# Three-product float32r split for the final low-rank product of h, with setup buffers and unit buffers sharing SBUF space

A Trainium2 kernel in raw Bass, reviewed for correctness before it was run.

## The reference

~~~python
import numpy as np
import jax
import jax.numpy as jnp
def _softmax(x, axis=-1):
    return jax.nn.softmax(x, axis=axis)
def _gelu(x):
    return jax.nn.gelu(x, approximate=True)
def _silu(x):
    return jax.nn.silu(x)
def _sigmoid(x):
    return jax.nn.sigmoid(x)
def _layernorm(x, axis=-1, eps=1e-05):
    m = jnp.mean(x, axis=axis, keepdims=True)
    v = jnp.var(x, axis=axis, keepdims=True)
    return (x - m) / jnp.sqrt(v + eps)
def _scatter_add(tgt, idx, src, axis=0):
    return tgt.at[idx].add(src)
def _segment_sum(src, seg, n):
    return jax.ops.segment_sum(src, seg, n)
kernel_name = 'mk_adaln_ffn_d1_seqx_r2_2e9d1d'
def setup_inputs(seed: int=0):
    np.random.seed(seed)
    _w = jnp.asarray
    def _rec_inputs():
        import jax
        import jax.numpy as jnp
        _rk = jax.random.key(seed)
        x = -0.000125 + 0.9999 * jax.random.normal(jax.random.fold_in(_rk, 1), (8, 512, 2048), jnp.float32)
        _lenS = 512 - jax.random.randint(jax.random.fold_in(_rk, 7), (8,), 0, max(1, 512 // 4) + 1, jnp.int32)
        _lenS2 = 512 - jax.random.randint(jax.random.fold_in(_rk, 8), (8,), 0, max(1, 512 // 4) + 1, jnp.int32)
        itok_B_0_23 = jax.random.randint(jax.random.fold_in(_rk, 11), (8,), 0, 24, jnp.int32)
        return (x, itok_B_0_23)
    x, itok_B_0_23 = _rec_inputs()
    def _L0_cond_setup():
        import jax, jax.numpy as jnp
        import numpy as np
        R = 16
        ALPHA = 32
        SCALING = ALPHA / R
        SLOTS = 32
        IN_F = 2048
        OUT_F = 2048
        B, T = (8, 512)
        key = jax.random.key(seed)
        k1, k2, k3, k4, k5, k6 = jax.random.split(key, 6)
        x = jax.random.normal(k1, (B, T, IN_F), dtype=jnp.float32)
        adapter_mapping = jax.random.randint(k2, (B,), 0, SLOTS, dtype=jnp.int32)
        W = jax.random.normal(k3, (OUT_F, IN_F), dtype=jnp.float32) * 0.02
        b = jax.random.normal(k4, (OUT_F,), dtype=jnp.float32) * 0.02
        lora_As = jax.random.normal(k5, (SLOTS, IN_F, R), dtype=jnp.float32) * 0.02
        lora_Bs = jax.random.normal(k6, (SLOTS, R, OUT_F), dtype=jnp.float32) * 0.02
        return {'x': x, 'adapter_mapping': adapter_mapping, 'W': W, 'b': b, 'lora_As': lora_As, 'lora_Bs': lora_Bs}
    _L0_cond_all = _L0_cond_setup()
    _L0_cond_in = {k: v for k, v in _L0_cond_all.items() if k in ('W', 'b', 'lora_As', 'lora_Bs')}
    del _L0_cond_all
    def _L0_ffn_setup():
        import jax, jax.numpy as jnp
        import numpy as np
        R = 16
        LORA_ALPHA = 16
        SCALING = LORA_ALPHA / R
        key = jax.random.key(seed)
        kx, kr, ka = jax.random.split(key, 3)
        B, S, D, DO, E = (4, 1024, 2048, 2048, 8)
        x = jax.random.normal(kx, (B, S, D), dtype=jnp.float32)
        bound_r = 1.0 / np.sqrt(D)
        route_w = jax.random.uniform(kr, (E, D), jnp.float32, -bound_r, bound_r)
        bound_a = 1.0 / np.sqrt(D)
        A = jax.random.uniform(ka, (E, R, D), jnp.float32, -bound_a, bound_a)
        kb = jax.random.fold_in(key, 7)
        Bw = jax.random.normal(kb, (E, DO, R), dtype=jnp.float32) * 0.02
        return {'x': x, 'route_w': route_w, 'A': A, 'Bw': Bw}
    _L0_ffn_all = _L0_ffn_setup()
    _L0_ffn_in = {k: v for k, v in _L0_ffn_all.items() if k in ('route_w', 'A', 'Bw')}
    del _L0_ffn_all
    return {'x': x, 'itok_B_0_23': itok_B_0_23, 'L0_cond_W': _L0_cond_in['W'], 'L0_cond_b': _L0_cond_in['b'], 'L0_cond_lora_As': _L0_cond_in['lora_As'], 'L0_cond_lora_Bs': _L0_cond_in['lora_Bs'], 'L0_ffn_route_w': _L0_ffn_in['route_w'], 'L0_ffn_A': _L0_ffn_in['A'], 'L0_ffn_Bw': _L0_ffn_in['Bw']}
def reference(x, itok_B_0_23, L0_cond_W, L0_cond_b, L0_cond_lora_As, L0_cond_lora_Bs, L0_ffn_route_w, L0_ffn_A, L0_ffn_Bw):
    import jax
    import jax.numpy as jnp
    def _L0_cond_ref(x, adapter_mapping, W, b, lora_As, lora_Bs):
        import jax, jax.numpy as jnp
        import numpy as np
        R = 16
        ALPHA = 32
        SCALING = ALPHA / R
        SLOTS = 32
        IN_F = 2048
        OUT_F = 2048
        B, T = (8, 512)
        base_out = jnp.einsum('bti,oi->bto', x, W) + b
        A = lora_As[adapter_mapping]
        Bm = lora_Bs[adapter_mapping]
        lora_h = jnp.einsum('bti,bir->btr', x, A)
        lora_out = jnp.einsum('btr,bro->bto', lora_h, Bm)
        return base_out + lora_out * SCALING
    def _L0_ffn_ref(x, route_w, A, Bw):
        import jax, jax.numpy as jnp
        import numpy as np
        R = 16
        LORA_ALPHA = 16
        SCALING = LORA_ALPHA / R
        logits = jnp.einsum('bsd,ed->bse', x, route_w)
        topk_v, topk_idx = jax.lax.top_k(logits, 1)
        E = logits.shape[-1]
        route_weight = jax.nn.one_hot(topk_idx[..., 0], E, dtype=logits.dtype) * topk_v
        h = jnp.einsum('bsd,erd->bser', x, A)
        wh = route_weight[..., None] * h
        out = jnp.einsum('bser,eor->bso', wh, Bw) * SCALING
        return out
    x = x + _L0_ffn_ref(_L0_cond_ref(x, itok_B_0_23, L0_cond_W, L0_cond_b, L0_cond_lora_As, L0_cond_lora_Bs), L0_ffn_route_w, L0_ffn_A, L0_ffn_Bw)
    return x
_drawn_inputs = setup_inputs
def setup_inputs(seed=0):
    import zlib
    import numpy as np
    out = dict(_drawn_inputs(seed))
    spreads = {}
    factors = {'L0_cond_b': 8.0, 'L0_cond_lora_As': 4.418, 'L0_cond_lora_Bs': 4.377}
    for name, (base, spread) in spreads.items():
        noise = np.random.default_rng([zlib.crc32(name.encode()), seed]).standard_normal(out[name].shape)
        drawn = base * np.exp(spread * noise) if base else spread * noise
        out[name] = jnp.asarray(drawn.astype(out[name].dtype))
    for name, factor in factors.items():
        out[name] = (out[name] * factor).astype(out[name].dtype)
    return out
~~~

## The kernel before

This version passed the check below.

~~~python
from contextlib import ExitStack
import concourse.bass as bass
from concourse import mybir
ALU = mybir.AluOpType
ACT = mybir.ActivationFunctionType
AX_X = mybir.AxisListType.X
F32 = mybir.dt.float32
F32R = mybir.dt.float32r
I32 = mybir.dt.int32
P = 128
GROUP = 32
NGROUPS = P // GROUP
def adaln_ffn(nc, xT, slot_of, W, PT, bias, loraA, loraB, BwT, outT):
    NB, NQ, _, PC, T = xT.shape
    C = NQ * PC
    NP2 = C // 2
    NWB, NWH, _, WO, WI = W.shape
    E = 8
    R = 16
    ER = E * R
    PN = ER + E
    SCALING = 32 / R
    NSLOTS = loraA.shape[0]
    TQ = T // P
    BIAS_ROW = E + R
    XRING = 12
    WRING = 8
    NPT = 4
    SRING = 4
    NWP = NWB * NWH
    NPIECES = NB * NQ
    assert ER == P and WI == 2 * P and NWB == NP2 and NB * R == P and BIAS_ROW < GROUP
    ctx = ExitStack()
    with ctx:
        def sb(name, shape, dt=F32, scope=ctx):
            return scope.enter_context(nc.sbuf_tensor(name, shape, dt))
        def psum(name, shape):
            return ctx.enter_context(nc.psum_tensor(name, shape, F32))
        def sem(name):
            return ctx.enter_context(nc.semaphore(name))
        phase1 = ExitStack()
        w_ring = sb("w_ring", [P, WRING, WO, WI], F32, phase1)
        phase1.close()
        x_hi = sb("x_hi", [P, SRING, 2, T], F32R)
        x_lo = sb("x_lo", [P, SRING, 2, T], F32R)
        assert WRING == 2 * SRING and WO * WI == 2 * T
        x_ring = sb("x_ring", [P, XRING, PC, T])
        lb = x_ring[:, 8, :, :].rearrange("p c t -> p (c t)").rearrange("p (b c r) -> p b c r", b=NB, c=C)
        bw_raw = x_ring[:, 9, :, :].rearrange("p c t -> p (c t)")
        place = x_ring[:, 10, 0:2, :].rearrange("p c t -> p (c t)").rearrange("p (b g j) -> p b g j", b=NB, g=NGROUPS)
        lb_cols = x_ring[:, 11, :, :].rearrange("p c t -> p (c t)").rearrange("p (c b r) -> p c b r", b=NB, c=C)
        EARLY = range(8, 12)
        pt = sb("pt", [P, C, PN])
        m_hi = sb("m_hi", [P, C, ER], F32R)
        m_lo = sb("m_lo", [P, C, ER], F32R)
        ext = [sb(f"ext{i}", [P, C, GROUP]) for i in range(2)]
        la = sb("la", [P, NB, C, R])
        bw_hi = sb("bw_hi", [P, C * P], F32R)
        bw_lo = sb("bw_lo", [P, C * P], F32R)
        g_all = sb("g_all", [P, NB, ER + GROUP])
        warm = sb("warm", [P, T], mybir.dt.bfloat16)
        ones = sb("ones", [P, 1])
        pb_sum = [sb(f"pb_sum{i}", [P, PN]) for i in range(2)]
        gz = sb("gz", [P, PN])
        bp = sb("bp", [P, PN])
        z = sb("z", [E + 1, PN])
        place_z = sb("place_z", [E + 1, NGROUPS, GROUP])
        e_bias = sb("e_bias", [P, 1])
        bias_sb = sb("bias_sb", [P, C])
        ident = sb("ident", [P, P])
        slots = sb("slots", [1, NB], I32)
        prefer = sb("prefer", [P, E])
        e_sb = sb("e_sb", [P, T])
        logt_sb = sb("logt_sb", [P, P])
        h_sb = sb("h_sb", [P, T])
        wh_hi = [sb(f"wh_hi{i}", [P, T], F32R) for i in range(2)]
        wh_lo = [sb(f"wh_lo{i}", [P, T], F32R) for i in range(2)]
        route = sb("route", [P, TQ, E, R])
        top = sb("top", [P, TQ])
        is_top = sb("is_top", [P, TQ, E])
        score = sb("score", [P, TQ, E])
        best = sb("best", [P, TQ])
        one_hot = sb("one_hot", [P, TQ, E])
        bank_e = psum("bank_e", [P, T])
        bank_h = psum("bank_h", [P, T])
        bank_r = psum("bank_r", [P, T])
        bank_l = psum("bank_l", [P, T])
        bank_out = [psum(f"bank_out{i}", [P, 2, T]) for i in range(2)]
        logits = bank_l[:, P:2 * P].rearrange("p (q j) -> p q j", j=GROUP)[:, :, 0:E]
        g_banks = [(bank_e, 0, 3), (bank_h, 3, 6), (bank_r, 6, NB)]
        d_slots, d_bias, d_bw, d_lb, d_la0, d_la = (sem(n) for n in ("d_slots", "d_bias", "d_bw", "d_lb", "d_la0", "d_la"))
        d_pt = [sem(f"d_pt{i}") for i in range(NPT)]
        d_w = [sem(f"d_w{i}") for i in range(WRING)]
        d_x = [sem(f"d_x{i}") for i in range(XRING)]
        d_out = [sem(f"d_out{i}") for i in range(XRING)]
        d_last = sem("d_last")
        c_zero, c_const, g_lb, g_ext = sem("c_zero"), sem("c_const"), sem("g_lb"), sem("g_ext")
        t_pb, t_bp, t_gz, t_g, t_w = (sem(n) for n in ("t_pb", "t_bp", "t_gz", "t_g", "t_w"))
        t_ext, t_main, t_logt, t_log, t_h, t_route, t_out = (sem(n) for n in ("t_ext", "t_main", "t_logt", "t_log", "t_h", "t_route", "t_out"))
        a_pb, a_bp, a_gz, a_bw, a_m = (sem(n) for n in ("a_pb", "a_bp", "a_gz", "a_bw", "a_m"))
        a_xhi, a_e, a_log, a_h, a_wh = (sem(n) for n in ("a_xhi", "a_e", "a_log", "a_h", "a_wh"))
        v_warm, v_pb, v_g, v_bw, v_m, v_xlo, v_top, v_route, v_wh, v_whlo, v_out = (
            sem(n) for n in ("v_warm", "v_pb", "v_g", "v_bw", "v_m", "v_xlo", "v_top", "v_route", "v_wh", "v_whlo", "v_out"))
        UNITS = [(b, 0, T) for b in range(NB - 1)] + [(NB - 1, t, T // 2) for t in (0, T // 2)]
        NU = len(UNITS)
        HELD = [2] * (NU - 1) + [3]
        def x_landed(eng, k):
            eng.wait_ge(d_x[k % XRING], 16 * (k // XRING + 1))
        def x_pair(u, j):
            b, t0, nt = UNITS[u]
            k = NQ * b + 2 * j // PC
            return x_ring[:, k % XRING, 2 * j % PC:2 * j % PC + 2, t0:t0 + nt]
        CONSTS = E + 7
        WARM_UP = 9
        BW_AT = 19
        BP_AT, G_AT = 20, 24
        def out_banks(u, j):
            nt = UNITS[u][2]
            if nt == T:
                return bank_out[j % 2][:, :, :]
            return bank_out[j // 2 % 2][:, j % 2, :].rearrange("p (i t) -> p i t", i=2)
        def pairs_added(u, j):
            if UNITS[u][2] == T:
                return NP2 * u + j - 1
            if UNITS[u - 1][2] == T and j < 4:
                return NP2 * u - 1 + j // 2
            return NP2 * u + j - 3
        block = ctx.enter_context(nc.Block())
        @block.sync
        def _(sp):
            def load_w(n):
                if n >= WRING:
                    sp.wait_ge(t_w, n - WRING + 1)
                sp.dma_start(w_ring[:, n % WRING, :, :], W[n // NWH, n % NWH]).then_inc(d_w[n % WRING], 16)
            def load_x(k):
                slot = k % XRING
                if k >= XRING:
                    sp.wait_ge(d_out[slot], 16 * (k // XRING))
                elif slot in EARLY:
                    sp.wait_ge(t_g, len(g_banks))
                    sp.wait_ge(a_bw, 1)
                    sp.wait_ge(v_bw, 1)
                sp.dma_start(x_ring[:, slot, :, :], xT[k // NQ, k % NQ]).then_inc(d_x[slot], 16)
            def store(k):
                sp.wait_ge(v_out, (k + 1) * (PC // 2))
                sp.dma_start(outT[k // NQ, k % NQ], x_ring[:, k % XRING, :, :]).then_inc(d_out[k % XRING], 16)
            for n in range(NWP):
                if n < NPT:
                    part = slice(n * C // NPT, (n + 1) * C // NPT)
                    sp.dma_start(pt[:, part, :], PT[:, part, :]).then_inc(d_pt[n], 16)
                load_w(n)
                if n == NPT:
                    sp.dma_start(bias_sb[:, :], bias).then_inc(d_bias, 16)
                if n == BW_AT:
                    sp.dma_start(bw_raw, BwT).then_inc(d_bw, 16)
                if n >= NWP - 4 * NQ and n % 4 == 3:
                    load_x((n - NWP + 4 * NQ) // 4)
            for k in range(NQ, XRING):
                load_x(k)
            LAG = 2
            LAST = NPIECES - NQ
            for k in range(LAST):
                store(k)
                if k >= LAG and k - LAG + XRING < NPIECES:
                    load_x(k - LAG + XRING)
            for u in range(NB - 1, NU):
                b, t0, nt = UNITS[u]
                for j in range(NP2):
                    sp.wait_ge(v_out, NP2 * u + j + 1)
                    q, c = 2 * j // PC, 2 * j % PC
                    sp.dma_start(outT[b, q, :, c:c + 2, t0:t0 + nt], x_pair(u, j)).then_inc(d_last, 16)
            for s in range(XRING):
                sp.wait_ge(d_out[s], 16 * len(range(s, LAST, XRING)))
            sp.wait_ge(d_last, 16 * NP2 * (NU - NB + 1))
        @block.gpsimd
        def _(pool):
            for t in (place, place_z[:, :, :], z[:, :], e_bias[:, :], g_all[:, :, PN:ER + GROUP], ident[:, :], ext[0][:, :, :], ext[1][:, :, :]):
                pool.memset(t, 0.0).then_inc(c_zero, 1)
            pool.memset(ones[:, :], 1.0).then_inc(c_const, 1)
            for e in range(E):
                pool.memset(prefer[:, e:e + 1], float(E - e)).then_inc(c_const, 1)
            pool.wait_ge(c_zero, 8)
            def where_zero(ap, value, base, pattern):
                pool.affine_select(out=ap, in_=ap, compare_op=ALU.not_equal, fill=value, base=base,
                                   pattern=pattern, channel_multiplier=1).then_inc(c_const, 1)
            where_zero(place[:, :, :, E:E + R], SCALING, 0, [[-R, NB], [0, NGROUPS], [-1, R]])
            where_zero(place_z[:, :, 0:E], 1.0, -1, [[0, NGROUPS], [-1, E]])
            where_zero(place_z[:, 0, BIAS_ROW:BIAS_ROW + 1], 1.0, 0, [[0, 1]])
            where_zero(z[:, ER:PN], 1.0, -1, [[-1, E]])
            where_zero(e_bias[:, :], 1.0, -BIAS_ROW, [[0, 1]])
            where_zero(ident[:, :], 1.0, 0, [[-1, P]])
            pool.wait_ge(d_lb, 16 * NB)
            pool.tensor_copy(lb_cols, lb.rearrange("p b c r -> p c b r")).then_inc(g_lb, 1)
            pool.wait_ge(d_la0, 16 * 2)
            for u, (b, _, _) in enumerate(UNITS):
                if u == 2:
                    pool.wait_ge(d_la, 16 * (NB - 2))
                if u >= 2:
                    pool.wait_ge(t_ext, u - 1)
                pool.tensor_copy(ext[u % 2][:, :, E:E + R], la[:, b, :, :]).then_inc(g_ext, 1)
        @block.scalar
        def _(act):
            act.dma_start(slots[:, :], slot_of).then_inc(d_slots, 16)
            act.wait_ge(d_slots, 16)
            slot = [act.value_load(slots[0:1, b:b + 1], min_val=0, max_val=NSLOTS - 1) for b in range(NB)]
            def load_a(b0, b1):
                for b in range(b0, b1):
                    act.dma_start(la[:, b, :, :].rearrange("p c r -> p (c r)"),
                                  loraA[bass.ds(slot[b], 1), :, :].rearrange("s p n -> p (s n)")).then_inc(
                                      d_la0 if b < 2 else d_la, 16)
            def copy(out, in_, done):
                act.activation(out, in_, ACT.Copy).then_inc(done, 1)
            def m_block(n):
                act.wait_ge(t_w, NWH * (n + 1))
                copy(m_hi[:, 2 * n:2 * n + 2, :], bank_out[n % 2][:, :, 0:ER], a_m)
                for i in range(2):
                    copy(ext[i][:, 2 * n:2 * n + 2, 0:E], bank_out[n % 2][:, :, ER:PN], a_m)
            act.wait_ge(c_const, CONSTS)
            for n in range(NWB):
                if n == 1:
                    for b in range(NB):
                        act.dma_start(lb[:, b, :, :].rearrange("p c r -> p (c r)"),
                                      loraB[bass.ds(slot[b], 1), :, :].rearrange("s p n -> p (s n)")).then_inc(d_lb, 16)
                    load_a(0, 2)
                if n == BP_AT // NWH:
                    act.wait_ge(t_bp, 1)
                    copy(bp[:, :], bank_l[:, 0:PN], a_bp)
                    act.wait_ge(t_pb, 1)
                    copy(z[0:1, :], bank_r[0:1, 0:PN], a_pb)
                if n == G_AT // NWH:
                    load_a(2, NB)
                    act.wait_ge(t_gz, 1)
                    copy(gz[:, :], bank_l[:, 0:PN], a_gz)
                if n == NWB - 2:
                    act.wait_ge(d_bw, 16)
                    copy(bw_hi[:, :], bw_raw, a_bw)
                m_block(n)
            def split_hi(u, j):
                b, _, nt = UNITS[u]
                g = NP2 * u + j
                if u == 0 and j < SRING:
                    act.wait_ge(t_w, NWP - WRING + j + 1)
                elif g >= SRING:
                    act.wait_ge(t_main, g - SRING + 1)
                x_landed(act, NQ * b + 2 * j // PC)
                copy(x_hi[:, g % SRING, :, 0:nt], x_pair(u, j), a_xhi)
            for j in range(SRING):
                split_hi(0, j)
            for u, (b, _, nt) in enumerate(UNITS):
                act.wait_ge(t_ext, u + 1)
                act.activation(e_sb[:, 0:nt], bank_e[:, 0:nt], ACT.Identity, bias=e_bias[:, 0:1]).then_inc(a_e, 1)
                for j in range(SRING, NP2):
                    split_hi(u, j)
                    if j == SRING:
                        act.wait_ge(t_logt, u + 1)
                        copy(logt_sb[0:nt // P * GROUP, :], bank_l[0:nt // P * GROUP, 0:P], a_log)
                if u + 1 < NU:
                    for j in range(SRING):
                        split_hi(u + 1, j)
                act.wait_ge(t_h, u + 1)
                if u >= 1:
                    act.wait_ge(v_whlo, u)
                copy(h_sb[:, 0:nt], bank_h[:, 0:nt], a_h)
                act.wait_ge(v_wh, u + 1)
                if u >= 2:
                    act.wait_ge(t_out, NP2 * (u - 1))
                copy(wh_hi[u % 2][:, 0:nt], h_sb[:, 0:nt], a_wh)
        @block.vector
        def _(dve):
            def sub(out, a, b, done):
                dve.tensor_tensor(out, a, b, ALU.subtract).then_inc(done, 1)
            def m_block(n):
                dve.wait_ge(a_m, 3 * (n + 1))
                sub(m_lo[:, 2 * n:2 * n + 2, :], bank_out[n % 2][:, :, 0:ER], m_hi[:, 2 * n:2 * n + 2, :], v_m)
            dve.memset(warm[:, :], 0.0).then_inc(v_warm, 1)
            dve.wait_ge(d_bias, 16)
            for c in range(C):
                if c % (C // NPT) == 0:
                    dve.wait_ge(d_pt[c // (C // NPT)], 16)
                if c == 0:
                    dve.tensor_scalar(pb_sum[0][:, :], pt[:, 0, :], bias_sb[:, 0:1], None, ALU.mult).then_inc(v_pb, 1)
                else:
                    dve.wait_ge(v_pb, c)
                    dve.scalar_tensor_tensor(out=pb_sum[c % 2][:, :], in0=pt[:, c, :], scalar=bias_sb[:, c:c + 1],
                                             in1=pb_sum[(c - 1) % 2][:, :], op0=ALU.mult, op1=ALU.add).then_inc(v_pb, 1)
            for n in range(NWB):
                if n == G_AT // NWH:
                    dve.wait_ge(a_gz, 1)
                    for i, (bank, b0, b1) in enumerate(g_banks):
                        dve.wait_ge(t_g, i + 1)
                        dve.tensor_tensor(g_all[:, b0:b1, 0:PN],
                                          bank[:, 0:(b1 - b0) * PN].rearrange("p (b n) -> p b n", n=PN),
                                          gz[:, :].unsqueeze(1).broadcast_to([P, b1 - b0, PN]), ALU.add).then_inc(v_g, 1)
                if n == NWB - 2:
                    dve.wait_ge(a_bw, 1)
                    sub(bw_lo[:, :], bw_raw, bw_hi[:, :], v_bw)
                m_block(n)
            def split_lo(u, j):
                nt = UNITS[u][2]
                g = NP2 * u + j
                if u == 0 and j < SRING:
                    dve.wait_ge(t_w, NWP - SRING + j + 1)
                elif g >= SRING:
                    dve.wait_ge(t_main, g - SRING + 1)
                dve.wait_ge(a_xhi, g + 1)
                sub(x_lo[:, g % SRING, :, 0:nt], x_pair(u, j), x_hi[:, g % SRING, :, 0:nt], v_xlo)
            def choose(u):
                q = UNITS[u][2] // P
                over_e = lambda ap: ap.unsqueeze(2).broadcast_to([P, q, E])
                over_r = lambda ap: ap.unsqueeze(3).broadcast_to([P, q, E, R])
                seen = logits[:, 0:q, :]
                dve.wait_ge(t_log, u + 1)
                n = 5 * u
                dve.tensor_reduce(top[:, 0:q], seen, AX_X, ALU.max).then_inc(v_top, 1)
                dve.wait_ge(v_top, n + 1)
                dve.tensor_tensor(is_top[:, 0:q, :], seen, over_e(top[:, 0:q]), ALU.is_ge).then_inc(v_top, 1)
                dve.wait_ge(v_top, n + 2)
                dve.tensor_tensor(score[:, 0:q, :], is_top[:, 0:q, :], prefer[:, :].unsqueeze(1).broadcast_to([P, q, E]),
                                  ALU.mult).then_inc(v_top, 1)
                dve.wait_ge(v_top, n + 3)
                dve.tensor_reduce(best[:, 0:q], score[:, 0:q, :], AX_X, ALU.max).then_inc(v_top, 1)
                dve.wait_ge(v_top, n + 4)
                dve.tensor_tensor(one_hot[:, 0:q, :], score[:, 0:q, :], over_e(best[:, 0:q]), ALU.is_equal).then_inc(v_top, 1)
                dve.wait_ge(v_top, n + 5)
                if u >= 1:
                    dve.wait_ge(t_route, u)
                dve.tensor_tensor(route[:, 0:q, :, :], over_r(one_hot[:, 0:q, :]), over_r(over_e(top[:, 0:q])),
                                  ALU.mult).then_inc(v_route, 1)
            def weigh(u):
                nt = UNITS[u][2]
                dve.wait_ge(a_h, u + 1)
                dve.wait_ge(t_route, u + 1)
                dve.tensor_tensor(h_sb[:, 0:nt], h_sb[:, 0:nt], bank_r[:, 0:nt], ALU.mult).then_inc(v_wh, 1)
            def weigh_lo(u):
                nt = UNITS[u][2]
                dve.wait_ge(a_wh, u + 1)
                sub(wh_lo[u % 2][:, 0:nt], h_sb[:, 0:nt], wh_hi[u % 2][:, 0:nt], v_whlo)
            def add_x(u, j):
                x = x_pair(u, j)
                dve.wait_ge(t_out, NP2 * u + j + 1)
                dve.tensor_tensor(x, out_banks(u, j), x, ALU.add).then_inc(v_out, 1)
            dve.wait_ge(c_const, CONSTS)
            for j in range(SRING):
                split_lo(0, j)
            for u in range(NU):
                for j in range(NP2):
                    if j < SRING:
                        split_lo(u, SRING + j)
                    elif u + 1 < NU:
                        split_lo(u + 1, j - SRING)
                    if j == 1:
                        choose(u)
                    if u >= 1 and 1 <= j <= NP2 - HELD[u]:
                        add_x(u - 1, j - 1)
                weigh(u)
                if u >= 1:
                    add_x(u - 1, NP2 - HELD[u])
                weigh_lo(u)
                if u >= 1:
                    for j in range(NP2 - HELD[u] + 1, NP2):
                        add_x(u - 1, j)
            for j in range(NP2):
                add_x(NU - 1, j)
        @block.tensor
        def _(pe):
            mm = pe.matmul
            def w_piece(n):
                blk, half = divmod(n, NWH)
                pe.wait_ge(d_w[n % WRING], 16 * (n // WRING + 1))
                if half == 0 and blk >= 2:
                    pe.wait_ge(v_m, blk - 1)
                for i in range(2):
                    for o in range(WO):
                        k = half * WO + o
                        if blk == 0 and i == 0 and k % (C // NPT) == 0:
                            pe.wait_ge(d_pt[k // (C // NPT)], 16)
                        last = mm(bank_out[blk % 2][:, i, 0:PN], w_ring[:, n % WRING, o, i * P:(i + 1) * P],
                                  pt[:, k, :], start=(k == 0), stop=(k == C - 1))
                last.then_inc(t_w, 1)
            pe.wait_ge(v_warm, 1)
            for _ in range(WARM_UP):
                mm(bank_h[:, :], warm[:, 0:P], warm[:, :], start=True, stop=True)
            for n in range(BP_AT):
                w_piece(n)
            pe.wait_ge(g_lb, 1)
            for c in range(C):
                last = mm(bank_l[:, 0:PN], lb_cols[:, c, :, :].rearrange("p b r -> p (b r)"), pt[:, c, :], start=(c == 0), stop=(c == C - 1))
            last.then_inc(t_bp, 1)
            pe.wait_ge(v_pb, C)
            pe.wait_ge(c_const, CONSTS)
            mm(bank_r[0:1, 0:PN], ones[:, :], pb_sum[(C - 1) % 2][:, :], start=True, stop=True).then_inc(t_pb, 1)
            for n in range(BP_AT, G_AT):
                w_piece(n)
            pe.wait_ge(a_bp, 1)
            pe.wait_ge(a_pb, 1)
            mm(bank_l[:, 0:PN], place_z[:, :, :], z[:, :], start=True, stop=True).then_inc(t_gz, 1)
            for bank, b0, b1 in g_banks:
                for b in range(b0, b1):
                    last = mm(bank[:, (b - b0) * PN:(b - b0 + 1) * PN], place[:, b, :, :], bp[:, :], start=True, stop=True)
                last.then_inc(t_g, 1)
            for n in range(G_AT, NWP):
                w_piece(n)
            def out_pair(u, j):
                nt = UNITS[u][2]
                if u == 0 and j < 2:
                    pe.wait_ge(v_m, NWB)
                else:
                    pe.wait_ge(v_out, pairs_added(u, j))
                if u == 0 and j == 0:
                    pe.wait_ge(v_bw, 1)
                if j == 0:
                    pe.wait_ge(v_whlo, u + 1)
                hi, lo = wh_hi[u % 2][:, 0:nt], wh_lo[u % 2][:, 0:nt]
                for i in range(2):
                    o = slice((2 * j + i) * P, (2 * j + i + 1) * P)
                    out = out_banks(u, j)[:, i, :]
                    mm(out, bw_hi[:, o], hi, start=True, stop=False)
                    mm(out, bw_hi[:, o], lo, start=False, stop=False)
                    last = mm(out, bw_lo[:, o], hi, start=False, stop=True)
                last.then_inc(t_out, 1)
            pe.wait_ge(v_g, len(g_banks))
            for u, (b, _, nt) in enumerate(UNITS):
                pe.wait_ge(g_ext, u + 1)
                if u >= 1:
                    pe.wait_ge(a_e, u)
                for r in range(C // NGROUPS):
                    for g in range(NGROUPS):
                        c = r * NGROUPS + g
                        if c % PC == 0:
                            x_landed(pe, NQ * b + c // PC)
                        if u == 0 and c % 2 == 0:
                            pe.wait_ge(a_m, 3 * (c // 2 + 1))
                        last = mm(bank_e[g * GROUP:(g + 1) * GROUP, 0:nt], ext[u % 2][:, c, :], x_pair(u, c // 2)[:, c % 2, :],
                                  start=(r == 0), stop=(r == C // NGROUPS - 1))
                last.then_inc(t_ext, 1)
                if u >= 1:
                    pe.wait_ge(a_h, u)
                else:
                    pe.wait_ge(v_m, NWB)
                h = bank_h[:, 0:nt]
                for j in range(NP2):
                    g = NP2 * u + j
                    pe.wait_ge(v_xlo, g + 1)
                    for i in range(2):
                        c = 2 * j + i
                        hi, lo = x_hi[:, g % SRING, i, 0:nt], x_lo[:, g % SRING, i, 0:nt]
                        mm(h, m_hi[:, c, :], hi, start=(c == 0), stop=False)
                        mm(h, m_hi[:, c, :], lo, start=False, stop=False)
                        last = mm(h, m_lo[:, c, :], hi, start=False, stop=False)
                    last.then_inc(t_main, 1)
                    if j == 0:
                        pe.wait_ge(a_e, u + 1)
                        if u >= 1:
                            pe.wait_ge(v_top, 5 * u)
                        for q in range(nt // P):
                            last = mm(bank_l[q * GROUP:(q + 1) * GROUP, 0:P], g_all[:, b, ER:ER + GROUP],
                                      e_sb[:, q * P:(q + 1) * P], start=True, stop=True)
                        last.then_inc(t_logt, 1)
                    if j == 1:
                        rows = nt // P * GROUP
                        pe.wait_ge(a_log, u + 1)
                        pe.transpose(bank_l[:, P:P + rows], logt_sb[0:rows, :], ident[0:rows, 0:rows]).then_inc(t_log, 1)
                    if u >= 1 and 1 <= j <= NP2 - HELD[u]:
                        out_pair(u - 1, j - 1)
                mm(h, g_all[:, b, 0:ER], e_sb[:, 0:nt], start=False, stop=True).then_inc(t_h, 1)
                pe.wait_ge(v_route, u + 1)
                if u >= 1:
                    pe.wait_ge(v_wh, u)
                for q in range(nt // P):
                    last = pe.transpose(bank_r[:, q * P:(q + 1) * P], route[:, q, :, :].rearrange("p e r -> p (e r)"),
                                        ident[:, :])
                last.then_inc(t_route, 1)
                if u >= 1:
                    for j in range(NP2 - HELD[u], NP2):
                        out_pair(u - 1, j)
            for j in range(NP2):
                out_pair(NU - 1, j)
def kernel(x, itok_B_0_23, L0_cond_W, L0_cond_b, L0_cond_lora_As, L0_cond_lora_Bs, L0_ffn_route_w, L0_ffn_A, L0_ffn_Bw):
    import numpy as np
    import concourse.bacc as bacc
    from concourse.bass_utils import run_bass_kernel_spmd
    x, slot_of, W, bias, loraA, loraB, route_w, A, Bw = (np.asarray(a) for a in (
        x, itok_B_0_23, L0_cond_W, L0_cond_b, L0_cond_lora_As, L0_cond_lora_Bs, L0_ffn_route_w, L0_ffn_A, L0_ffn_Bw))
    nb, t, d = x.shape
    dout, din = W.shape
    nslots, _, r = loraA.shape
    e = route_w.shape[0]
    c, pc, wblock, wo = d // P, 4, 2 * P, 4
    arrays = {
        "xT": x.reshape(nb, t, c // pc, pc, P).transpose(0, 2, 4, 3, 1),
        "slot_of": slot_of.reshape(1, nb),
        "W": W.reshape(dout // (wo * P), wo, P, din // wblock, wblock).transpose(3, 0, 2, 1, 4),
        "PT": np.concatenate([A.reshape(e * r, dout), route_w]).reshape(e * r + e, dout // P, P).transpose(2, 1, 0),
        "bias": bias.reshape(dout // P, P).T,
        "loraA": loraA.reshape(nslots, c, P, r).transpose(0, 2, 1, 3).reshape(nslots, P, c * r),
        "loraB": loraB.reshape(nslots, r, dout // P, P).transpose(0, 3, 2, 1).reshape(nslots, P, dout // P * r),
        "BwT": Bw.transpose(0, 2, 1).reshape(e * r, dout),
    }
    arrays = {name: np.ascontiguousarray(a) for name, a in arrays.items()}
    nc = bacc.Bacc("TRN2", target_bir_lowering=False, num_devices=1)
    ins = [nc.dram_tensor(name, a.shape, mybir.dt.from_np(a.dtype), kind="ExternalInput").ap() for name, a in arrays.items()]
    outT = nc.dram_tensor("outT", arrays["xT"].shape, F32, kind="ExternalOutput").ap()
    adaln_ffn(nc, *ins, outT)
    got = run_bass_kernel_spmd(nc, [arrays], core_ids=[0]).results[0]["outT"]
    return np.ascontiguousarray(got.transpose(0, 4, 1, 3, 2).reshape(nb, t, d))
~~~

## The change

The last product into `bank_h`, the per-sample map G applied to `e_sb`, was a plain fp32 matmul. It becomes three float32r matmuls over high and low parts, as the main product already does. G is split once into `g_hi` and `g_lo`, and its routing columns stay in fp32 in `g_route`. `e_sb` is split every unit into `e_hi` on ScalarE and `e_lo` on VectorE. To make room, `pt`, `g_a`, `bp` and `gz` are allocated in a scope that closes, and `e_hi`, `e_lo`, `wh_hi`, `wh_lo` and `route` take the same bytes once setup is over.

~~~diff
--- before.py
+++ after.py
@@ -49,34 +49,42 @@
         bw_raw = x_ring[:, 9, :, :].rearrange("p c t -> p (c t)")
         place = x_ring[:, 10, 0:2, :].rearrange("p c t -> p (c t)").rearrange("p (b g j) -> p b g j", b=NB, g=NGROUPS)
         lb_cols = x_ring[:, 11, :, :].rearrange("p c t -> p (c t)").rearrange("p (c b r) -> p c b r", b=NB, c=C)
         EARLY = range(8, 12)
-        pt = sb("pt", [P, C, PN])
+        phase1 = ExitStack()
+        pt = sb("pt", [P, C, PN], F32, phase1)
+        g_a = sb("g_a", [P, NB, ER], F32, phase1)
+        bp = sb("bp", [P, PN], F32, phase1)
+        gz = sb("gz", [P, PN], F32, phase1)
+        phase1.close()
+        e_hi = sb("e_hi", [P, T], F32R)
+        e_lo = sb("e_lo", [P, T], F32R)
+        wh_hi = [sb(f"wh_hi{i}", [P, T], F32R) for i in range(2)]
+        wh_lo = [sb(f"wh_lo{i}", [P, T], F32R) for i in range(2)]
+        route = sb("route", [P, TQ, E, R])
+        assert C * PN + NB * ER + 2 * PN <= 6 * T + TQ * ER, "the second lot covers the first"
+        pb_sum = [sb(f"pb_sum{i}", [P, PN]) for i in range(2)]
+        bias_sb = sb("bias_sb", [P, C])
+        warm = sb("warm", [P, T], mybir.dt.bfloat16)
         m_hi = sb("m_hi", [P, C, ER], F32R)
         m_lo = sb("m_lo", [P, C, ER], F32R)
         ext = [sb(f"ext{i}", [P, C, GROUP]) for i in range(2)]
         la = sb("la", [P, NB, C, R])
         bw_hi = sb("bw_hi", [P, C * P], F32R)
         bw_lo = sb("bw_lo", [P, C * P], F32R)
-        g_all = sb("g_all", [P, NB, ER + GROUP])
-        warm = sb("warm", [P, T], mybir.dt.bfloat16)
+        g_hi = sb("g_hi", [P, NB, ER], F32R)
+        g_lo = sb("g_lo", [P, NB, ER], F32R)
+        g_route = sb("g_route", [P, NB, GROUP])
         ones = sb("ones", [P, 1])
-        pb_sum = [sb(f"pb_sum{i}", [P, PN]) for i in range(2)]
-        gz = sb("gz", [P, PN])
-        bp = sb("bp", [P, PN])
         z = sb("z", [E + 1, PN])
         place_z = sb("place_z", [E + 1, NGROUPS, GROUP])
         e_bias = sb("e_bias", [P, 1])
-        bias_sb = sb("bias_sb", [P, C])
         ident = sb("ident", [P, P])
         slots = sb("slots", [1, NB], I32)
         prefer = sb("prefer", [P, E])
         e_sb = sb("e_sb", [P, T])
         logt_sb = sb("logt_sb", [P, P])
         h_sb = sb("h_sb", [P, T])
-        wh_hi = [sb(f"wh_hi{i}", [P, T], F32R) for i in range(2)]
-        wh_lo = [sb(f"wh_lo{i}", [P, T], F32R) for i in range(2)]
-        route = sb("route", [P, TQ, E, R])
         top = sb("top", [P, TQ])
         is_top = sb("is_top", [P, TQ, E])
         score = sb("score", [P, TQ, E])
         best = sb("best", [P, TQ])
@@ -96,12 +104,12 @@
         d_last = sem("d_last")
         c_zero, c_const, g_lb, g_ext = sem("c_zero"), sem("c_const"), sem("g_lb"), sem("g_ext")
         t_pb, t_bp, t_gz, t_g, t_w = (sem(n) for n in ("t_pb", "t_bp", "t_gz", "t_g", "t_w"))
         t_ext, t_main, t_logt, t_log, t_h, t_route, t_out = (sem(n) for n in ("t_ext", "t_main", "t_logt", "t_log", "t_h", "t_route", "t_out"))
-        a_pb, a_bp, a_gz, a_bw, a_m = (sem(n) for n in ("a_pb", "a_bp", "a_gz", "a_bw", "a_m"))
-        a_xhi, a_e, a_log, a_h, a_wh = (sem(n) for n in ("a_xhi", "a_e", "a_log", "a_h", "a_wh"))
-        v_warm, v_pb, v_g, v_bw, v_m, v_xlo, v_top, v_route, v_wh, v_whlo, v_out = (
-            sem(n) for n in ("v_warm", "v_pb", "v_g", "v_bw", "v_m", "v_xlo", "v_top", "v_route", "v_wh", "v_whlo", "v_out"))
+        a_pb, a_bp, a_gz, a_ghi, a_bw, a_m = (sem(n) for n in ("a_pb", "a_bp", "a_gz", "a_ghi", "a_bw", "a_m"))
+        a_xhi, a_e, a_ehi, a_log, a_h, a_wh = (sem(n) for n in ("a_xhi", "a_e", "a_ehi", "a_log", "a_h", "a_wh"))
+        v_warm, v_pb, v_g, v_glo, v_elo, v_bw, v_m, v_xlo, v_top, v_route, v_wh, v_whlo, v_out = (
+            sem(n) for n in ("v_warm", "v_pb", "v_g", "v_glo", "v_elo", "v_bw", "v_m", "v_xlo", "v_top", "v_route", "v_wh", "v_whlo", "v_out"))
         UNITS = [(b, 0, T) for b in range(NB - 1)] + [(NB - 1, t, T // 2) for t in (0, T // 2)]
         NU = len(UNITS)
         HELD = [2] * (NU - 1) + [3]
         def x_landed(eng, k):
@@ -173,9 +181,9 @@
                 sp.wait_ge(d_out[s], 16 * len(range(s, LAST, XRING)))
             sp.wait_ge(d_last, 16 * NP2 * (NU - NB + 1))
         @block.gpsimd
         def _(pool):
-            for t in (place, place_z[:, :, :], z[:, :], e_bias[:, :], g_all[:, :, PN:ER + GROUP], ident[:, :], ext[0][:, :, :], ext[1][:, :, :]):
+            for t in (place, place_z[:, :, :], z[:, :], e_bias[:, :], g_route[:, :, :], ident[:, :], ext[0][:, :, :], ext[1][:, :, :]):
                 pool.memset(t, 0.0).then_inc(c_zero, 1)
             pool.memset(ones[:, :], 1.0).then_inc(c_const, 1)
             for e in range(E):
                 pool.memset(prefer[:, e:e + 1], float(E - e)).then_inc(c_const, 1)
@@ -230,8 +238,11 @@
                 if n == G_AT // NWH:
                     load_a(2, NB)
                     act.wait_ge(t_gz, 1)
                     copy(gz[:, :], bank_l[:, 0:PN], a_gz)
+                if n == NWB - 1:
+                    act.wait_ge(v_g, 2 * len(g_banks))
+                    copy(g_hi[:, :, :], g_a[:, :, :], a_ghi)
                 if n == NWB - 2:
                     act.wait_ge(d_bw, 16)
                     copy(bw_hi[:, :], bw_raw, a_bw)
                 m_block(n)
@@ -248,8 +259,12 @@
                 split_hi(0, j)
             for u, (b, _, nt) in enumerate(UNITS):
                 act.wait_ge(t_ext, u + 1)
                 act.activation(e_sb[:, 0:nt], bank_e[:, 0:nt], ACT.Identity, bias=e_bias[:, 0:1]).then_inc(a_e, 1)
+                act.wait_ge(a_e, u + 1)
+                if u >= 1:
+                    act.wait_ge(t_h, u)
+                copy(e_hi[:, 0:nt], e_sb[:, 0:nt], a_ehi)
                 for j in range(SRING, NP2):
                     split_hi(u, j)
                     if j == SRING:
                         act.wait_ge(t_logt, u + 1)
@@ -287,11 +302,15 @@
                 if n == G_AT // NWH:
                     dve.wait_ge(a_gz, 1)
                     for i, (bank, b0, b1) in enumerate(g_banks):
                         dve.wait_ge(t_g, i + 1)
-                        dve.tensor_tensor(g_all[:, b0:b1, 0:PN],
-                                          bank[:, 0:(b1 - b0) * PN].rearrange("p (b n) -> p b n", n=PN),
-                                          gz[:, :].unsqueeze(1).broadcast_to([P, b1 - b0, PN]), ALU.add).then_inc(v_g, 1)
+                        sums = bank[:, 0:(b1 - b0) * PN].rearrange("p (b n) -> p b n", n=PN)
+                        for out, cut in ((g_a[:, b0:b1, :], slice(0, ER)), (g_route[:, b0:b1, 0:E], slice(ER, PN))):
+                            shared = gz[:, cut].unsqueeze(1).broadcast_to([P, b1 - b0, cut.stop - cut.start])
+                            dve.tensor_tensor(out, sums[:, :, cut], shared, ALU.add).then_inc(v_g, 1)
+                if n == NWB - 1:
+                    dve.wait_ge(a_ghi, 1)
+                    sub(g_lo[:, :, :], g_a[:, :, :], g_hi[:, :, :], v_glo)
                 if n == NWB - 2:
                     dve.wait_ge(a_bw, 1)
                     sub(bw_lo[:, :], bw_raw, bw_hi[:, :], v_bw)
                 m_block(n)
@@ -349,8 +368,10 @@
                     elif u + 1 < NU:
                         split_lo(u + 1, j - SRING)
                     if j == 1:
                         choose(u)
+                        dve.wait_ge(a_ehi, u + 1)
+                        sub(e_lo[:, 0:UNITS[u][2]], e_sb[:, 0:UNITS[u][2]], e_hi[:, 0:UNITS[u][2]], v_elo)
                     if u >= 1 and 1 <= j <= NP2 - HELD[u]:
                         add_x(u - 1, j - 1)
                 weigh(u)
                 if u >= 1:
@@ -417,9 +438,9 @@
                     mm(out, bw_hi[:, o], hi, start=True, stop=False)
                     mm(out, bw_hi[:, o], lo, start=False, stop=False)
                     last = mm(out, bw_lo[:, o], hi, start=False, stop=True)
                 last.then_inc(t_out, 1)
-            pe.wait_ge(v_g, len(g_banks))
+            pe.wait_ge(v_glo, 1)
             for u, (b, _, nt) in enumerate(UNITS):
                 pe.wait_ge(g_ext, u + 1)
                 if u >= 1:
                     pe.wait_ge(a_e, u)
@@ -452,18 +473,21 @@
                         pe.wait_ge(a_e, u + 1)
                         if u >= 1:
                             pe.wait_ge(v_top, 5 * u)
                         for q in range(nt // P):
-                            last = mm(bank_l[q * GROUP:(q + 1) * GROUP, 0:P], g_all[:, b, ER:ER + GROUP],
+                            last = mm(bank_l[q * GROUP:(q + 1) * GROUP, 0:P], g_route[:, b, :],
                                       e_sb[:, q * P:(q + 1) * P], start=True, stop=True)
                         last.then_inc(t_logt, 1)
                     if j == 1:
                         rows = nt // P * GROUP
                         pe.wait_ge(a_log, u + 1)
                         pe.transpose(bank_l[:, P:P + rows], logt_sb[0:rows, :], ident[0:rows, 0:rows]).then_inc(t_log, 1)
                     if u >= 1 and 1 <= j <= NP2 - HELD[u]:
                         out_pair(u - 1, j - 1)
-                mm(h, g_all[:, b, 0:ER], e_sb[:, 0:nt], start=False, stop=True).then_inc(t_h, 1)
+                pe.wait_ge(v_elo, u + 1)
+                mm(h, g_hi[:, b, :], e_hi[:, 0:nt], start=False, stop=False)
+                mm(h, g_hi[:, b, :], e_lo[:, 0:nt], start=False, stop=False)
+                mm(h, g_lo[:, b, :], e_hi[:, 0:nt], start=False, stop=True).then_inc(t_h, 1)
                 pe.wait_ge(v_route, u + 1)
                 if u >= 1:
                     pe.wait_ge(v_wh, u)
                 for q in range(nt // P):
~~~

## The check

The check is the build for the chip, then a run in the instruction-level simulator with its race detector on. The run must end, and the outputs must be finite and agree with the reference within bounds. The ways it can end:

A. it passes
B. a data race: two accesses to the same memory (SBUF, PSUM or DRAM) that nothing orders, a PSUM bank conflict among them
C. a semaphore race: a wait that different increments can meet, or an increment or clear that is not ordered with a wait and can change what the wait sees
D. deadlock or hang: instructions wait on each other for ever, whether the build finds the cycle, the simulator stops, or the run times out
E. NaN or inf turns up in an output or on the way
F. wrong values: finite, but they differ from the reference by more than the check allows
G. a read of memory that was never written or still holds another tile's data, or an access out of bounds
H. the build refuses the kernel: no space, an operand or instruction that the hardware rules do not allow, or a check of the builder such as low-precision accumulation
I. the chip stops the program with an error

## The review, before the run

**Overlay map (fp32 words per partition).** First lot: `pt` 0–2176, `g_a` 2176–3200, `bp` 3200–3336, `gz` 3336–3472. Second lot: `e_hi` 0–512, `e_lo` 512–1024, `wh_hi` 1024–2048, `wh_lo` 2048–3072, `route` 3072–3584. The assert holds, 3472 ≤ 3584, so `pb_sum`, `bias_sb` and `warm` lie past both lots. This is the place that deserves the least trust, because every reuse rests on chained waits.

- `e_hi` and `wh_hi` (ScalarE) over `pt`:
  - The piece matmuls are covered by `act.wait_ge(t_w, NWH * (n + 1))`, which reaches 32 at n = 7.
  - The `bp` matmuls are covered by `act.wait_ge(t_bp, 1)`.
  - VectorE's `pb_sum` reads go through `pe.wait_ge(v_pb, C)` to `t_pb`, which ScalarE waits for.
  - The `pt` loads are behind `d_pt`, taken by PE and VectorE.
- `e_lo` (VectorE) over `pt`: `dve.wait_ge(a_ehi, u + 1)` inherits all of the above.
- `wh_lo` over the tail of `pt` and over `g_a`: ScalarE's read of `g_a` ends at `a_ghi`, which VectorE waits for. VectorE's own read goes `v_glo` → PE → `t_logt` → ScalarE → `t_log`, which `choose(0)` waits for.
- `route` over the last block of `g_a`, `bp` and `gz`: PE's reads of `bp` end at `t_g` = 3, waited for by VectorE. The `gz` reads end at `v_g` = 6, which reaches VectorE again through `a_ghi`.

**G.** There are three banks with two adds each, so `v_g` ends at 6, matching `act.wait_ge(v_g, 2 * len(g_banks))`. `g_hi` → `a_ghi` → `g_lo` → `v_glo` → `pe.wait_ge(v_glo, 1)`. That single wait also covers `g_route` and the reuse of `bank_e`, `bank_h` and `bank_r`.

**`g_route` written twice.** Pool now zeroes the whole tile, and VectorE then fills columns 0–7; before, the two ranges were disjoint. VectorE's own `c_const` wait comes only after the block loop. However, `a_gz` follows ScalarE's `act.wait_ge(c_const, CONSTS)`. CONSTS is 15 = 1 + 8 + 6, and the six selects come after `pool.wait_ge(c_zero, 8)`. The memset is therefore ordered first.

**`e_sb`, `e_hi`, `e_lo` per unit.** `act.wait_ge(a_e, u + 1)` orders ScalarE's read of its own `e_sb`. VectorE's read of `e_sb` and `e_hi` ends at `v_elo`, PE waits for that before the matmul that raises `t_h`, and ScalarE waits for `t_h` before `h_sb` and hence before the next `e_sb`. The next `e_hi` waits for `t_h` = u. The next `e_lo` inherits that through `a_ehi`. Each of `a_ehi` and `v_elo` rises once in each of the nine units.

**Progress.** NWH is 4, so `G_AT // NWH` is 6. ScalarE raises `a_gz` at n = 6 and needs `v_g` only at n = 7. VectorE does its adds at n = 6 and needs `a_ghi` at n = 7. PE's piece 28 needs only `v_m` = 6. In the unit loop ScalarE copies `e_hi` before `logt_sb`, so `a_ehi` has already risen when `choose` has passed its wait for `t_log`. No cycle found.

**PSUM.** The group in `bank_h` opens at c = 0 and stays the only group there. The three new matmuls use `start=False`, and only the last stops it.

**Space.** The change removes 6288 words and adds 5888. My total is about 52,150 of the 53,248 words that the Trainium skill's SBUF page leaves usable on trn2.

**Dtypes and shapes.** All four new matmul operands are written as F32R by ScalarE copies or VectorE subtracts, exactly like `m_hi`/`x_lo`. `sums[:, :, cut]` and the broadcast of `gz[:, cut]` match at widths 128 and 8. Each add has one PSUM input. No reference to `g_all` is left.

**Numerics.** Only lo·lo is dropped, as in the main product. The logits still use fp32 `g_route` with fp32 `e_sb`, so the routing choice does not move.

**Uninitialised reads.** `e_sb` is written on all 128 partitions for the same `nt` that is split and read.

Chances: A 93%, B 2.5%, C 0.5%, D 1%, E 0.3%, F 1%, G 0.5%, H 1%, I 0.2%.
Forecast: A

## The result

The version passed the check.

## An earlier try

An earlier version of this change failed with a data race:

~~~text
RaceCondition: Single-core race (core 0)
WRITE(m_hi) without proper synchronization with prior op READ(bias_sb) which is DVE instruction #2, but this WRITE is only synchronized with DVE instructions through #1.
Prior Instruction I-838 : DVE TensorScalarPtr wait:S[d_pt0]>=16 out=[dt.float32@pb_sum0_set:[[136, 128], [1, 136]]] in=[dt.float32@pt_set:[[2176, 128], [1, 136]], dt.float32@bias_sb_set:[[16, 128], [1, 1]]] op0=AluOpType.mult reverse0=False op1=AluOpType.bypass reverse1=False apply_transpose=False is_tensor_scalar_addr=False is_scalar_tensor_tensor=False is_tensor_tensor_scan=False negate_second_output=False  update:S[v_pb]++1
Current Instruction I-415 : ACT Activation wait:S[t_w]>=4 out=[dt.float32r@m_hi_set:[[2048, 128], [1, 256]]] in=[dt.float32@bank_out0_set:[[1024, 128], [512, 2], [1, 128]], 0, 1, 0] func=ActivationFunctionType.Copy  update:S[a_m]++1
~~~

From that version to this one:

~~~diff
--- before.py
+++ after.py
@@ -55,15 +55,16 @@
         g_a = sb("g_a", [P, NB, ER], F32, phase1)
         bp = sb("bp", [P, PN], F32, phase1)
         gz = sb("gz", [P, PN], F32, phase1)
-        pb_sum = [sb(f"pb_sum{i}", [P, PN], F32, phase1) for i in range(2)]
-        bias_sb = sb("bias_sb", [P, C], F32, phase1)
-        warm = sb("warm", [P, T], mybir.dt.bfloat16, phase1)
         phase1.close()
         e_hi = sb("e_hi", [P, T], F32R)
         e_lo = sb("e_lo", [P, T], F32R)
         wh_hi = [sb(f"wh_hi{i}", [P, T], F32R) for i in range(2)]
         wh_lo = [sb(f"wh_lo{i}", [P, T], F32R) for i in range(2)]
         route = sb("route", [P, TQ, E, R])
+        assert C * PN + NB * ER + 2 * PN <= 6 * T + TQ * ER, "the second lot covers the first"
+        pb_sum = [sb(f"pb_sum{i}", [P, PN]) for i in range(2)]
+        bias_sb = sb("bias_sb", [P, C])
+        warm = sb("warm", [P, T], mybir.dt.bfloat16)
         m_hi = sb("m_hi", [P, C, ER], F32R)
         m_lo = sb("m_lo", [P, C, ER], F32R)
         ext = [sb(f"ext{i}", [P, C, GROUP]) for i in range(2)]
@@ -132,7 +133,6 @@
             if UNITS[u - 1][2] == T and j < 4:
                 return NP2 * u - 1 + j // 2
             return NP2 * u + j - 3
-        print("LEFT", nc.sbuf_bytes_remaining)
         block = ctx.enter_context(nc.Block())
         @block.sync
         def _(sp):
~~~

## Why

Two layouts of this idea were run. They differ only in which setup buffers share bytes with the later ones (a debug print was also removed and the assert added), and one raced while the other passed.

**Overlay boundary.** In fp32 words per partition, the second lot is `e_hi` 0–512, `e_lo` to 1024, `wh_hi` to 2048, `wh_lo` to 3072 and `route` to 3584.
- In the earlier try the first lot also held `pb_sum`, `bias_sb` and `warm`. By size, `bias_sb` was at 3744–3760 and the lot ended at 4016.
- `m_hi` therefore began at 3584, inside the first lot. Its first block covers 3584–3840.

The race report confirms this overlap. The write waits for `S[t_w]>=4`, which is `act.wait_ge(t_w, NWH * (n + 1))` at n = 0. Through PE that wait reaches only `pe.wait_ge(v_warm, 1)`, VectorE's first instruction. The first bias product is the second.

ScalarE learns that the bias sums are done at n = 2 at the earliest: its wait for `t_w` = 12 lies behind PE's `pe.wait_ge(v_m, blk - 1)` at piece 8, and VectorE raises `v_m` only after the sums. The wait on the sums' own product, `act.wait_ge(t_pb, 1)`, comes at n = 20 // 4 = 5. Buffers of the second lot are first written after the block loop, but `m_hi` is written inside it. The final layout puts the three buffers past both lots, and the assert checks 3472 ≤ 3584. With the earlier try's lot, the same comparison would have been 4016 ≤ 3584.

**What orders the remaining overlaps.**
- `e_hi` and `wh_hi` over `pt`: ScalarE has passed `t_w` = 32, `t_bp` and `t_pb`, so PE and VectorE have finished with `pt`.
- `e_lo`, and `wh_lo` over the tail of `pt`: `dve.wait_ge(a_ehi, u + 1)` carries those waits over to VectorE.
- `wh_lo` and the head of `route` over `g_a`: ScalarE's read ends at `a_ghi`. VectorE's own read goes through `v_glo` and PE to `dve.wait_ge(t_log, u + 1)`, which comes before both writes.
- The rest of `route` over `bp` and `gz`: `t_g` closes the reads of `bp`, and `v_g` = 6 returned through `a_ghi` closes those of `gz`.

**The split of G.** Each of three banks now raises `v_g` twice, and `act.wait_ge(v_g, 2 * len(g_banks))` asks for all six. Left at `len(g_banks)` = 3, the wait would pass after both adds of the first bank and one of the second. ScalarE would then copy the last samples of `g_a` with nothing ordering their writes (not run).

**The per-unit split.** `pe.wait_ge(v_elo, u + 1)` does two jobs. It makes `e_lo` complete before the matmuls, and it puts VectorE's reads of `e_sb` and `e_hi` before `t_h`, which ScalarE takes before it rewrites either. Both orders also follow from `pe.wait_ge(v_xlo, g + 1)` at j = 6, because VectorE runs `split_lo(u, 6)` after the `e_lo` subtraction in its queue. The new wait states the dependence directly, and dropping it need not open a hazard as the loop is now ordered (not run). The new `act.wait_ge(t_h, u)` repeats a wait that ScalarE already passed in the previous unit, before `copy(h_sb...)`.

**`g_route`.** Pool zeroes all of it and VectorE writes part. `act.wait_ge(c_const, CONSTS)` precedes `a_gz`, and Pool's selects follow `pool.wait_ge(c_zero, 8)`, so the zeroing is first.

**Numbers.** `bank_h` remains one accumulation group, and only the product of the two low parts is dropped. The logits keep fp32 operands.

The pass does not show the size of the error margin or which waits are individually needed. The earlier report names one conflict only. By the same arithmetic the first block of `m_hi` also touched `pb_sum`, but no report shows that.

## On a chip

No chip run is shown, so how closely float32r products on silicon match the simulator, and what the change does to run time, stay open. The VectorE page of the Trainium skill says that consecutive instructions on one engine do not make a read-after-write safe; the code waits explicitly in such places, for example `act.wait_ge(a_e, u + 1)` before `e_sb` is read, but that rests on reading the code.

## The review in hindsight

The forecast of A was right. The deciding step was the overlay map with word offsets: "The assert holds, 3472 ≤ 3584, so `pb_sum`, `bias_sb` and `warm` lie past both lots." That is exactly the boundary on which the earlier try failed, and the review also named the overlay as the place deserving least trust.

It then followed the overlapping pairs to the engine that does the later write, including the reader that is the same engine as the writer.

Two small gaps are real. For `route` it lists "the last block of `g_a`, `bp` and `gz`" but spells out only `bp` and `gz`. The words 3072–3200 of `g_a` are safe by the chain given one bullet earlier for `wh_lo`, because `choose` waits for `t_log` before it writes `route`; the review does not say so there. For `wh_lo` it names the tail of `pt` but spells out only `g_a`; the waits that VectorE inherits through `a_ehi`, given for `e_lo`, cover that tail.

## What to carry to other kernels

When buffers of a closed scope share bytes with later ones, lay out both lots with offsets and see which buffer starts where the second lot ends. If the first lot is longer, the next allocation also lies over it, and that buffer may be written much earlier than the intended ones, as `m_hi` was in the earlier try. Assert that the second lot covers the first, then check for each overlapping pair that the later writer has waited, directly or through a chain, for every earlier reader and writer.
